# A change to a kernel

A Trainium2 kernel in raw Bass for eight cores. Each change is traced through the code before it is run; then its result is given, and at the end why.

## The inputs

From the reference program:

~~~python
kernel_name = 'mk_sandwich_d1_jaxref_4096_87aedc'
def setup_inputs(seed: int = 0):
    np.random.seed(seed)
    _w = jnp.asarray
    def _L0_attn_setup():
        import jax, jax.numpy as jnp
        import numpy as np
        BLOCK_H = 32
        BLOCK_W = 32
        N_FEAT = 4096
        K_FEAT = 4096
        key = jax.random.key(seed)
        k1, k2, k3 = jax.random.split(key, 3)
        data = jax.random.normal(k1, (4, 1024, K_FEAT), dtype=jnp.float32)
        weight = jax.random.normal(k2, (N_FEAT, K_FEAT), dtype=jnp.float32) * 0.02
        nb, kb = (N_FEAT // BLOCK_H, K_FEAT // BLOCK_W)
        block_pattern = jax.random.randint(k3, (nb, kb), 0, 2, dtype=jnp.int32)
        mask = jnp.repeat(jnp.repeat(block_pattern, BLOCK_H, axis=0), BLOCK_W, axis=1)
        return {'data': data, 'weight': weight, 'mask': mask}
    _L0_attn_in = _L0_attn_setup()
    def _L0_ffn_setup():
        import jax, jax.numpy as jnp
        import numpy as np
        N_EXPERTS = 28
        TOP_K = 2
        RANK = 8
        LORA_ALPHA = 16
        SCALING = LORA_ALPHA / RANK
        TEMP = 1.0
        key = jax.random.key(seed)
        ks = jax.random.split(key, 5)
        B, S, D_IN, D_OUT = (4, 2048, 4096, 4096)
        x = jax.random.normal(ks[0], (B, S, D_IN), dtype=jnp.float32)
        base_W = jax.random.normal(ks[1], (D_OUT, D_IN), dtype=jnp.float32) * (1.0 / np.sqrt(D_IN))
        gate_W = jax.random.normal(ks[2], (N_EXPERTS, D_IN), dtype=jnp.float32) * (1.0 / np.sqrt(D_IN))
        lora_A = jax.random.normal(ks[3], (N_EXPERTS, RANK, D_IN), dtype=jnp.float32) * (1.0 / np.sqrt(D_IN))
        lora_B = jax.random.normal(ks[4], (N_EXPERTS, D_OUT, RANK), dtype=jnp.float32) * 0.01
        return {'x': x, 'base_W': base_W, 'gate_W': gate_W, 'lora_A': lora_A, 'lora_B': lora_B}
    _L0_ffn_in = _L0_ffn_setup()
    _d = {
        "L0_attn_data": _L0_attn_in["data"],
        "L0_attn_weight": _L0_attn_in["weight"],
        "L0_attn_mask": _L0_attn_in["mask"],
        "L0_ffn_base_W": _L0_ffn_in["base_W"],
        "L0_ffn_gate_W": _L0_ffn_in["gate_W"],
        "L0_ffn_lora_A": _L0_ffn_in["lora_A"],
        "L0_ffn_lora_B": _L0_ffn_in["lora_B"],
    }
    _x0 = _d["L0_attn_data"]
    _d["L0_attn_data"] = jax.random.normal(jax.random.fold_in(jax.random.key(seed), 1), (1, 16384, 4096), dtype=_x0.dtype)
    del _x0
    return _d
~~~

## The kernel

This version passes the check below. Parts that the changes do not touch are left out, as marked.

~~~python
import numpy as np
import ml_dtypes
import concourse.bass as bass
import concourse.mybir as mybir
from concourse.bass_utils import run_bass_kernel_spmd
F32 = mybir.dt.float32
BF16 = mybir.dt.bfloat16
I32 = mybir.dt.int32
AF = mybir.ActivationFunctionType
ALU = mybir.AluOpType
AX = mybir.AxisListType
NEG_BIG = -1e30
EPS = 1e-5
RSQRT_SEED = 1597463007.0
D = 4096
T = 2048
NT = 16
KC = 32
SW = 512
NW = 256
NE = 28
R = 8
ER = NE * R
AGW = ER + NE
SCALING = 2.0
SLOT = 16 * SW
G0 = list(range(0, 8))
G1 = list(range(8, 16))
ALL = G0 + G1
BANKS = 8
class Job:
    def __init__(self, n0, nw, col, pieces, tiles, sub=4):
        self.n0 = n0
        self.nw = nw
        self.col = col
        self.pieces = pieces
        self.tiles = tiles
        self.subs = [tiles[i:i + sub] for i in range(0, len(tiles), sub)]
def jobs():
    a, b, n = [], [], 0
    for j in range(2):
        a.append(Job(j * NW, NW, j, [(n, 0, 32)], ALL))
        n += 1
    for w, tiles in ((1, ALL), (2, ALL), (3, ALL), (4, ALL), (5, G0), (6, G0),
                     (7, ALL), (6, G1), (5, G1)):
        a.append(Job(w * SW, SW, w + 1, [(n, 0, 16), (n + 1, 16, 32)], tiles))
        n += 2
    ag = [n]
    n += 1
    for w in range(7):
        b.append(Job(w * SW, SW, w, [(n, 0, 16), (n + 1, 16, 32)], G0))
        n += 2
    ag.append(n)
    n += 1
    b.append(Job(7 * SW, SW, 7, [(n, 0, 16), (n + 1, 16, 32)], ALL))
    n += 2
    for w in range(6, -1, -1):
        b.append(Job(w * SW, SW, w, [(n, 0, 16), (n + 1, 16, 32)], G1,
                     sub=1 if w == 0 else 4))
        n += 2
    return a, ag, b
JA, AG_ITEM, JB = jobs()
NCA = 9
NCB = 8
def steps():
    for t in range(4):
        yield "tp", None, [t]
        yield "a", JA[0], [t]
    for t in range(4):
        yield "a", JA[1], [t]
    for t in range(4, NT):
        yield "tp", None, [t]
        yield "a", JA[0], [t]
        yield "a", JA[1], [t]
    for job in JA[2:]:
        for sub in job.subs:
            yield "a", job, sub
    for t in G0:
        yield "h", 0, [t]
    for job in JB[:7]:
        for sub in job.subs:
            yield "b", job, sub
    for t in G1:
        yield "h", 1, [t]
    for job in JB[7:]:
        for sub in job.subs:
            yield "b", job, sub
class Count:
    def __init__(self):
        self.unit_free = []
        self.out_of = {}
        self.store_of = {}
        self.sub_done = {}
        self.item_free = {}
        self.jobs_out = {}
        ev = hu = m = first = 0
        for kind, job, tiles in steps():
            if kind == "tp":
                for _ in range(4):
                    ev += 1
                    self.unit_free.append(("ev", ev))
            elif kind == "h":
                hu += 1
                self.unit_free.append(("hu", hu))
                if tiles[0] in (G0[-1], G1[-1]):
                    self.item_free[AG_ITEM[job]] = ("hs", hu)
# ... lines 107 to 120 left out
CNT = Count()
# ... lines 122 to 129 left out
    ag = agf.reshape(KC, 128, AGW).transpose(1, 0, 2)
# ... lines 131 to 142 left out
def build(nc, io):
    x_ap, xp_ap, y_ap = io["x"], io["xp"], io["y"]
    wtn, wtw, mk, bw = io["wtn"], io["wtw"], io["mk"], io["bw"]
    ag, lb, id_ap = io["ag"], io["lb"], io["id"]
    stg = {"a": nc.dram_tensor("stga", [NT, 128, D], BF16).ap(),
           "b": nc.dram_tensor("stgb", [NT, 128, D], BF16).ap()}
    x1s = nc.dram_tensor("x1s", [NT, 128, D], BF16).ap()
    from contextlib import ExitStack
    st_ = ExitStack()
    sb = lambda name, shape, dt: st_.enter_context(nc.sbuf_tensor(name, shape, dt))
    sem = lambda name: st_.enter_context(nc.semaphore(name))
    pair = lambda n: [sem(n + "0"), sem(n + "1")]
    xT = sb("xT", [128, NT * D], BF16)
    ring = sb("ring", [128, 3 * SLOT], BF16)
    misc = sb("misc", [128, 12288], BF16)
    evs = sb("evs", [128, 2 * 1024], BF16)
    reg = sb("reg", [128, 4096], BF16)
    hfb = sb("hfb", [128, 512], BF16)
    ident = sb("ident", [128, 128], BF16)
    acol = sb("acol", [128, NT * NCA], F32)
    qcol = sb("qcol", [128, NT * NCA], F32)
    bm = sb("bm", [128, 128], F32)
    msum = sb("msum", [128, 128], F32)
    bst = sb("bst", [128, 48], F32)
    sst = sb("sst", [128, 576], F32)
    ps = [st_.enter_context(nc.psum_tensor(f"ps{i}", [128, 512], F32))
          for i in range(BANKS)]
    off = {}
    cur = 0
    for name, n in (("mv", 2), ("v1", 4), ("hv", 4), ("t4", 4), ("r0", NT),
                    ("nm0", NT), ("asum", 4), ("qsum", 4), ("mu", 4),
                    ("rA", NT), ("mrA", NT), ("r1", 1), ("rB", NT),
                    ("mrB", NT), ("lg", 4 * NE), ("m8", 32), ("i1", 8),
                    ("i2", 8), ("z1", NE), ("z2", NE), ("k1", 4 * NE),
                    ("k2", 4 * NE)):
        off[name] = cur
        cur += n
    assert cur <= 576
    gx = sb("gx", [128, 64], F32)
    goff = {"d": 0, "e": 4, "o": 8, "p1": 12, "p2": 16, "t": 20, "c1": 24,
            "c2": 28, "t3": 32}
    def S(name, i=0, n=1):
        return sst[:, off[name] + i:off[name] + i + n]
    def G(name, i=0, n=1):
        return gx[:, goff[name] + i:goff[name] + i + n]
    def slot(t):
        return xT[:, t * D:(t + 1) * D]
    def lhsT(t, k):
        return xT[:, t * D + k * 128:t * D + (k + 1) * 128]
    def slot3(t):
        return slot(t).rearrange("p (k z) -> p k z", k=KC, z=128)
    def wslot(item, n=SLOT):
        b = (item % 3) * SLOT
        return ring[:, b:b + n]
    def xset(t):
        return t % 2 if t < 12 else 0
    def xprev(t):
        return t - 2 if t < 12 else (10 if t == 12 else t - 1)
    def xuse(t):
        return t // 2 if t < 12 else t - 12 + 6
    def xf(t):
        if xset(t) == 0:
            return misc[:, 0:8192].bitcast(F32)
        return xT[:, 12 * D:14 * D].bitcast(F32)
    def xn(t):
        return misc[:, 8192:12288] if xset(t) == 0 else slot(14)
    hb = misc[:, 8192:12288]
    def xr(n):
        b = n % 4
        return misc[:, b * 2048:(b + 1) * 2048].bitcast(F32)
    def mpiece(q):
        return reg[:, (q % 2) * 2048:(q % 2 + 1) * 2048]
    def hbt(g):
        return reg[:, 0:2048] if g == 0 else misc[:, 0:2048]
    def lbt(j):
        return reg[:, 2048 + (j % 2) * 1024:2048 + (j % 2 + 1) * 1024]
    def fz(t):
        return slot(4 * (t % 2))
    def fx(t):
        return slot(4 * (t % 2) + 1)
    def fo(t):
        b = 4 * (t % 2) + 2
        return xT[:, b * D:(b + 2) * D].bitcast(F32)
    s_w = [sem(f"s_w{i}") for i in range(3)]
    s_m = pair("s_m"); s_lb = pair("s_lb"); s_x = pair("s_x")
    s_st = pair("s_st"); s_id = sem("s_id")
    s_y = [sem(f"s_y{i}") for i in range(2)]
    s_xr = [sem(f"s_xr{i}") for i in range(4)]
    s_x1w = pair("s_x1w"); s_hT = pair("s_hT"); s_hb = pair("s_hb")
    s_z = pair("s_z"); s_fx = pair("s_fx"); s_out = pair("s_out")
    c_tp = sem("c_tp"); c_mm = sem("c_mm"); c_hs = sem("c_hs")
    c_ra = sem("c_ra"); c_ev = sem("c_ev"); c_hu = sem("c_hu")
    c_xn = sem("c_xn"); c_r0 = sem("c_r0"); c_mr = sem("c_mr")
    c_wm = sem("c_wm"); c_v = sem("c_v"); c_x1 = sem("c_x1")
    c_h = sem("c_h"); c_hf = sem("c_hf"); c_d = sem("c_d")
    c_e = sem("c_e"); c_y = sem("c_y")
    free_sem = {"ev": c_ev, "hu": c_hu, "hs": c_hs, "ra": c_ra, "mm": c_mm}
    def wait_bank(eng, u):
        if u >= BANKS:
            what, n = CNT.unit_free[u - BANKS]
            eng.wait_ge(free_sem[what], n)
    def wait_store(eng, d):
        for e in (d, d - 1):
            if e >= 0:
                eng.wait_ge(s_st[e % 2], 16 * (e // 2 + 1))
    def wait_use(eng, pr, n):
        eng.wait_ge(pr[n % 2], 16 * (n // 2 + 1))
    NPIECE = 64
    with nc.Block() as block:
        @block.gpsimd
        def _(g):
            def mask_of(q0, n):
                for q in range(q0, q0 + n):
                    if q >= 2:
                        g.wait_ge(c_mr, q - 1)
                    g.dma_start(mpiece(q), mk[q // 8][:, (q % 8) * 2048:
                                                      (q % 8 + 1) * 2048]
                                ).then_inc(s_m[q % 2], 16)
            def weights(item, dst, src):
                if item >= 3:
                    what, n = CNT.item_free[item - 3]
                    g.wait_ge(free_sem[what], n)
                g.dma_start(dst, src).then_inc(s_w[item % 3], 16)
            def a_piece(job, h):
                item = job.pieces[h][0]
                if job.nw == NW:
                    src = wtn[job.n0 // NW]
                else:
                    src = wtw[job.n0 // SW - 1][h]
                weights(item, wslot(item), src)
            def b_job(j):
                job = JB[j]
                w = job.n0 // SW
                if j >= 2:
                    before = JB[j - 2]
                    g.wait_ge(c_mm, CNT.jobs_out["b", before.n0,
                                                 before.tiles[-1]])
                else:
                    g.wait_ge(c_mr, NPIECE)
                g.dma_start(lbt(j), lb[w]).then_inc(s_lb[j % 2], 16)
                for h in range(2):
                    item = job.pieces[h][0]
                    weights(item, wslot(item), bw[w][h])
            mask_of(0, 4)
            a_piece(JA[0], 0)
            mask_of(4, 4)
            a_piece(JA[1], 0)
            mask_of(8, 8)
            a_piece(JA[2], 0)
            made = 16
            for j in range(2, len(JA)):
                if made < NPIECE:
                    mask_of(made, 8)
                    made += 8
                a_piece(JA[j], 1)
                if j + 1 < len(JA):
                    a_piece(JA[j + 1], 0)
            weights(AG_ITEM[0], wslot(AG_ITEM[0], KC * AGW), ag)
            for j in range(7):
                b_job(j)
            weights(AG_ITEM[1], wslot(AG_ITEM[1], KC * AGW), ag)
            for j in range(7, len(JB)):
                b_job(j)
        @block.sync
        def _(sy):
            sy.dma_start(ident[:], id_ap).then_inc(s_id, 16)
            for t in range(NT):
                if t >= 2:
                    sy.wait_ge(c_xn, xprev(t) + 1)
                sy.dma_start(xf(t), xp_ap[t * 128:(t + 1) * 128, :]
                             ).then_inc(s_x[xset(t)], 16)
            def load_y(t):
                wait_store(sy, CNT.store_of["a", t])
                sy.dma_start(slot(t), stg["a"][t]).then_inc(s_y[t % 2], 16)
            def load_xr(t, c):
                n = t * 4 + c
                if n >= 4:
                    sy.wait_ge(c_x1, n - 3)
                sy.dma_start(xr(n), x_ap[t * 128:(t + 1) * 128,
                                         c * 1024:(c + 1) * 1024]
                             ).then_inc(s_xr[n % 4], 16)
            def between(tiles):
                for t in tiles[:2]:
                    load_y(t)
                for c in range(4):
                    load_xr(tiles[0], c)
                for t in tiles:
                    if t + 1 in tiles:
                        for c in range(4):
                            load_xr(t + 1, c)
                    sy.wait_ge(c_x1, 4 * (t + 1))
                    sy.dma_start(x1s[t], slot(t)).then_inc(s_x1w[t % 2], 16)
                    if t + 2 in tiles:
                        load_y(t + 2)
                    sy.wait_ge(c_h, t + 1)
                    wait_use(sy, s_x1w, t)
                    for q in range(2):
                        sy.dma_start(
                            slot3(t)[:, 16 * q:16 * (q + 1), :],
                            hb[:, 2048 * q:2048 * (q + 1)].rearrange(
                                "t (k z) -> t k z", k=16, z=128),
                            transpose=True).then_inc(s_hT[t % 2], 16)
            def gates(g, tiles):
                for t in tiles:
                    sy.wait_ge(c_hf, t + 1)
                    i = t % 8
                    sy.dma_start(
                        hbt(g).rearrange("p (k z) -> p k z", k=2, z=1024)[
                            :, :, i * 128:(i + 1) * 128],
                        hfb[:, (t % 2) * 256:(t % 2 + 1) * 256].rearrange(
                            "t (k z) -> t k z", k=2, z=128),
                        transpose=True).then_inc(s_hb[t % 2], 16)
            between(G0)
            gates(0, G0)
            between(G1)
            gates(1, G1)
            def load_final(t):
                if t == 0:
                    wait_store(sy, CNT.store_of["b", G0[-1]])
                wait_store(sy, CNT.store_of["b", t])
                if t >= 2:
                    sy.wait_ge(c_y, 2 * (t - 1))
                sy.dma_start(fz(t), stg["b"][t]).then_inc(s_z[t % 2], 16)
                sy.dma_start(fx(t), x1s[t]).then_inc(s_fx[t % 2], 16)
            load_final(0)
            load_final(1)
            for t in range(NT):
                for q in range(2):
                    sy.wait_ge(c_y, 2 * t + q + 1)
                    sy.dma_start(y_ap[t * 128:(t + 1) * 128,
                                      q * 2048:(q + 1) * 2048],
                                 fo(t)[:, q * 2048:(q + 1) * 2048]
                                 ).then_inc(s_out[t % 2], 16)
                if t + 2 < NT:
                    load_final(t + 2)
            sy.wait_ge(s_out[0], 32 * (NT // 2))
            sy.wait_ge(s_out[1], 32 * (NT // 2))
        @block.tensor
        def _(pe):
            u = 0
            hs = 0
            seen = set()
            def bank(n):
                return ps[n % BANKS]
            def piece_ready(kind, item):
                if item in seen:
                    return
                seen.add(item)
                if kind == "a":
                    pe.wait_ge(c_wm, item + 1)
                else:
                    pe.wait_ge(s_w[item % 3], 16 * (item // 3 + 1))
            def token_ready(kind, t):
                if (kind, t) in seen:
                    return
                seen.add((kind, t))
                if kind == "a":
                    pe.wait_ge(c_ev, tp_done[t])
                else:
                    pe.wait_ge(s_hT[t % 2], 32 * (t // 2 + 1))
            tp_done = {}
            n = 0
            for kind, job, tiles in steps():
                if kind == "tp":
                    n += 4
                    tp_done[tiles[0]] = n
                elif kind != "h":
                    n += len(tiles)
            for kind, job, tiles in steps():
                if kind == "tp":
                    t = tiles[0]
                    if t == 0:
                        pe.wait_ge(s_id, 16)
                    pe.wait_ge(c_xn, t + 1)
                    for q in range(4):
                        wait_bank(pe, u)
                        for k in range(8):
                            ins = pe.transpose(
                                bank(u)[:].bitcast(BF16)[:, k * 128:(k + 1) * 128],
                                xn(t)[:, (8 * q + k) * 128:(8 * q + k + 1) * 128],
                                ident[:])
                        ins.then_inc(c_tp, 1)
                        u += 1
                elif kind == "h":
                    t = tiles[0]
                    piece_ready("h", AG_ITEM[job])
                    token_ready("b", t)
                    wait_bank(pe, u)
                    w = wslot(AG_ITEM[job])
                    for k in range(KC):
                        ins = pe.matmul(bank(u)[:, 0:AGW], lhsT(t, k),
                                        w[:, k * AGW:(k + 1) * AGW],
                                        start=(k == 0), stop=(k == KC - 1))
                    ins.then_inc(c_hs, 1)
                    u += 1
                else:
# ... lines 439 to 441 left out
                    for h, (item, k0, k1) in enumerate(job.pieces):
                        last = h == len(job.pieces) - 1
                        piece_ready(kind, item)
                        w = wslot(item)
                        for i, t in enumerate(tiles):
                            b = bank(u + i)
                            if h == 0:
                                token_ready(kind, t)
                                wait_bank(pe, u + i)
                            for k in range(k0, k1):
                                ins = pe.matmul(
# ... lines 453 to 456 left out
                            if last and low:
                                wait_use(pe, s_lb, j)
                                if ("g", t) not in seen:
                                    seen.add(("g", t))
                                    pe.wait_ge(s_hb[t % 2], 16 * (t // 2 + 1))
                                for c in range(2):
                                    z = c * 1024 + (t % 8) * 128
                                    ins = pe.matmul(
# ... lines 465 to 467 left out
                            if last:
                                ins.then_inc(c_mm, 1)
                            elif tiles[-1] == job.tiles[-1] and t == tiles[-1]:
                                ins.then_inc(c_ra, 1)
                    u += len(tiles)
        @block.scalar
        def _(sc):
            u = 0
            tp = 0
            m = 0
            ev = 0
            for kind, job, tiles in steps():
                if kind == "tp":
                    t = tiles[0]
                    sc.wait_ge(c_r0, t + 1)
                    if t >= 2:
                        sc.wait_ge(c_tp, 4 * (xprev(t) + 1))
                    sc.activation(xn(t), xf(t), AF.Identity,
                                  bias=S("nm0", t), scale=S("r0", t)
                                  ).then_inc(c_xn, 1)
                    for q in range(4):
                        tp += 1
                        sc.wait_ge(c_tp, tp)
                        sc.activation(slot(t)[:, q * 1024:(q + 1) * 1024],
                                      ps[u % BANKS][:].bitcast(BF16), AF.Copy
                                      ).then_inc(c_ev, 1)
                        ev += 1
                        u += 1
                elif kind == "h":
                    t = tiles[0]
                    if t % 4 == 3:
                        sc.wait_ge(c_d, t // 4 + 1)
                        sc.activation(G("e", 0, 4), G("d", 0, 4), AF.Exp
                                      ).then_inc(c_e, 1)
                    u += 1
                else:
                    for t in tiles:
# ... lines 505 to 507 left out
                        m += 1
                        sc.wait_ge(c_mm, m)
                        if half == 0 and d >= 2:
                            wait_use(sc, s_st, d - 2)
                        e0 = (d % 2) * 1024 + half * 512
                        p = ps[u % BANKS][:, 0:job.nw]
                        sc.activation(evs[:, e0:e0 + job.nw], p, AF.Copy,
                                      accum_out=acol[:, col:col + 1])
                        sc.activation(p, p, AF.Square,
                                      accum_out=qcol[:, col:col + 1]
                                      ).then_inc(c_ev, 1)
                        ev += 1
                        u += 1
# ... lines 521 to 528 left out
                        else:
                            dst = stg[kind][first[1]:t + 1, :,
                                            job.n0:job.n0 + job.nw].transpose(
                                                [1, 0, 2])
                        sc.wait_ge(c_ev, ev)
                        sc.dma_start(dst, src).then_inc(s_st[d % 2], 16)
        @block.vector
        def _(v):
            nv = {"n": 0}
            def vf(ins):
                ins.then_inc(c_v, 1)
                nv["n"] += 1
            def vw():
                v.wait_ge(c_v, nv["n"])
            def rsqrt(out, n):
                vw()
                vf(v.tensor_scalar(S("hv", 0, n), S("v1", 0, n), -0.5, None,
                                   ALU.mult))
                vf(v.tensor_scalar(out.bitcast(I32), S("v1", 0, n).bitcast(I32),
                                   -0.5, RSQRT_SEED, ALU.mult, ALU.add))
                for _ in range(3):
                    vw()
                    vf(v.tensor_tensor(S("t4", 0, n), out, out, ALU.mult))
                    vw()
                    vf(v.tensor_tensor(S("t4", 0, n), S("t4", 0, n),
                                       S("hv", 0, n), ALU.mult))
                    vw()
                    vf(v.scalar_tensor_tensor(out, S("t4", 0, n), 1.5, out,
                                              ALU.add, ALU.mult))
            def mask_of(q0, n):
                for q in range(q0, q0 + n):
                    v.wait_ge(s_m[q % 2], 16 * (q // 2 + 1))
                    v.tensor_reduce(msum[:, 2 * q:2 * q + 2],
                                    mpiece(q).rearrange("p (b z) -> p b z",
                                                        b=2, z=1024),
                                    AX.X, ALU.add).then_inc(c_mr, 1)
                v.wait_ge(c_mr, q0 + n)
                vf(v.tensor_scalar(bm[:, 2 * q0:2 * (q0 + n)],
                                   msum[:, 2 * q0:2 * (q0 + n)], 0.0, None,
                                   ALU.is_gt))
            def masked(job, h):
                item, k0, k1 = job.pieces[h]
                w3 = wslot(item).rearrange("p (k n) -> p k n", k=k1 - k0,
                                           n=job.nw)
                vw()
                v.wait_ge(s_w[item % 3], 16 * (item // 3 + 1))
                nb = job.nw // 32
                for b in range(nb):
                    c = job.n0 // 32 + b
                    ins = v.tensor_scalar(w3[:, :, b * 32:(b + 1) * 32],
                                          w3[:, :, b * 32:(b + 1) * 32],
                                          bm[:, c:c + 1], None, ALU.mult)
                ins.then_inc(c_wm, 1)
            def token_stats(t):
                v.wait_ge(s_x[xset(t)], 16 * (xuse(t) + 1))
                for c in range(8):
                    vf(v.bn_stats(bst[:, 6 * c:6 * c + 6],
                                  xf(t)[:, 512 * c:512 * (c + 1)]))
                vw()
                vf(v.bn_aggr(S("mv", 0, 2), bst[:]))
                vw()
                vf(v.tensor_scalar(S("v1"), S("mv", 1), EPS, None, ALU.add))
                rsqrt(S("r0", t), 1)
                vw()
                v.scalar_tensor_tensor(S("nm0", t), S("mv", 0), -1.0,
                                       S("r0", t), ALU.mult, ALU.mult
                                       ).then_inc(c_r0, 1)
            def out_stats(kind, tiles, nc_, rname, mname):
                v.wait_ge(c_ev, CNT.sub_done[kind, tiles[-1]])
                t0 = tiles[0]
                a3 = acol[:, t0 * NCA:(t0 + 4) * NCA].rearrange(
                    "p (t c) -> p t c", t=4, c=NCA)[:, :, 0:nc_]
                q3 = qcol[:, t0 * NCA:(t0 + 4) * NCA].rearrange(
                    "p (t c) -> p t c", t=4, c=NCA)[:, :, 0:nc_]
                vf(v.tensor_reduce(S("asum", 0, 4), a3, AX.X, ALU.add))
                vf(v.tensor_reduce(S("qsum", 0, 4), q3, AX.X, ALU.add))
                vw()
                vf(v.tensor_scalar(S("mu", 0, 4), S("asum", 0, 4), 1.0 / D,
                                   None, ALU.mult))
                vw()
                vf(v.tensor_tensor(S("t4", 0, 4), S("mu", 0, 4),
                                   S("mu", 0, 4), ALU.mult))
                vw()
                vf(v.scalar_tensor_tensor(S("v1", 0, 4), S("qsum", 0, 4),
                                          1.0 / D, S("t4", 0, 4), ALU.mult,
                                          ALU.subtract))
                vw()
                vf(v.tensor_scalar(S("v1", 0, 4), S("v1", 0, 4), 0.0, EPS,
                                   ALU.max, ALU.add))
                rsqrt(S(rname, t0, 4), 4)
                vw()
                vf(v.tensor_tensor(S(mname, t0, 4), S("mu", 0, 4),
                                   S(rname, t0, 4), ALU.mult))
                vw()
            def between(t):
                if t % 4 == 0:
                    out_stats("a", list(range(t, t + 4)), NCA, "rA", "mrA")
                wait_use(v, s_y, t)
                y = slot(t)
                for c in range(4):
                    n = 4 * t + c
                    v.wait_ge(s_xr[n % 4], 16 * (n // 4 + 1))
                    vf(v.tensor_scalar(xr(n), xr(n), S("mrA", t), None,
                                       ALU.subtract))
                    vw()
                    yc = y[:, 1024 * c:1024 * (c + 1)]
                    v.scalar_tensor_tensor(yc, yc, S("rA", t), xr(n), ALU.mult,
                                           ALU.add).then_inc(c_x1, 1)
                    v.wait_ge(c_x1, n + 1)
                    for e in range(2):
                        vf(v.bn_stats(bst[:, 12 * c + 6 * e:12 * c + 6 * e + 6],
                                      yc[:, 512 * e:512 * (e + 1)]))
                vw()
                vf(v.bn_aggr(S("mv", 0, 2), bst[:]))
                vw()
                vf(v.tensor_scalar(S("v1"), S("mv", 1), EPS, None, ALU.add))
                rsqrt(S("r1"), 1)
                vw()
                if t >= 1:
                    v.wait_ge(s_hT[(t - 1) % 2], 32 * ((t - 1) // 2 + 1))
                v.tensor_scalar(hb, y, S("mv", 0), S("r1"), ALU.subtract,
                                ALU.mult).then_inc(c_h, 1)
            def unit_of_h():
                out, n = {}, 0
                for kind, job, tiles in steps():
                    if kind == "h":
                        out[tiles[0]] = n
                    n += 4 if kind == "tp" else len(tiles)
                return out
            hu = unit_of_h()
            def gates(tiles):
# ... lines 660 to 683 left out
                v.tensor_tensor(G("d", 0, 4).unsqueeze(2), m3[:, :, 1:2],
                                m3[:, :, 0:1], ALU.subtract).then_inc(c_d, 1)
                v.wait_ge(c_e, tiles[0] // 4 + 1)
                vf(v.tensor_scalar(G("o", 0, 4), G("e", 0, 4), 1.0, None,
# ... lines 688 to 702 left out
                for i, t in enumerate(tiles):
# ... lines 704 to 707 left out
                    vf(v.scalar_tensor_tensor(S("k1", i * NE, NE),
                                              S("k1", i * NE, NE), G("c1", i),
                                              S("k2", i * NE, NE), ALU.mult,
                                              ALU.add))
                    vw()
                    if t >= 2:
                        wait_use(v, s_hb, t - 2)
                    z = (t % 2) * 256
                    v.tensor_tensor(
                        hfb[:, z:z + ER].rearrange("p (e r) -> p e r", e=NE,
                                                   r=R),
                        p[:, 0:ER].rearrange("p (e r) -> p e r", e=NE, r=R),
                        S("k1", i * NE, NE).unsqueeze(2).to_broadcast(
                            [128, NE, R]),
                        ALU.mult).then_inc(c_hu, 1)
                    v.wait_ge(c_hu, t + 1)
                    vf(v.tensor_copy(hfb[:, z + ER:z + 256], G("t3", 0, 32)))
                    vw()
                    v.tensor_copy(G("o", 0, 1), G("p1", 0, 1)).then_inc(c_hf, 1)
            def final(t):
                if t % 4 == 0:
                    out_stats("b", list(range(t, t + 4)), NCB, "rB", "mrB")
                wait_use(v, s_fx, t)
                if t >= 2:
                    v.wait_ge(s_out[t % 2], 32 * (t // 2))
                for q in range(2):
                    r = slice(2048 * q, 2048 * (q + 1))
                    vf(v.tensor_scalar(fo(t)[:, r], fx(t)[:, r], S("mrB", t),
                                       None, ALU.subtract))
                    if q == 0:
                        wait_use(v, s_z, t)
                    vw()
                    v.scalar_tensor_tensor(fo(t)[:, r], fz(t)[:, r],
                                           S("rB", t), fo(t)[:, r], ALU.mult,
                                           ALU.add).then_inc(c_y, 1)
            vf(v.memset(S("i1", 0, 8), NEG_BIG))
            vf(v.memset(S("i2", 0, 8), NEG_BIG))
            vf(v.memset(gx[:], 0.0))
            token_stats(0)
            mask_of(0, 4)
            token_stats(1)
# ... lines 749 to 767 left out
                    made += 8
            masked(JA[8], 1)
            masked(JA[9], 0)
            for t in range(4):
                between(t)
            masked(JA[9], 1)
            between(4)
            masked(JA[10], 0)
            between(5)
            between(6)
            masked(JA[10], 1)
            between(7)
            gates(G0[0:4])
            gates(G0[4:8])
            for t in G1:
                between(t)
            gates(G1[0:4])
            gates(G1[4:8])
            for t in ALL:
                final(t)
    st_.close()
    return nc
def kernel(L0_attn_data, L0_attn_weight, L0_attn_mask, L0_ffn_base_W,
# ... lines 791 to 806 left out
    io["x"] = nc.dram_tensor("x", [T, D], F32, kind="ExternalInput").ap()
    io["xp"] = nc.dram_tensor("xp", [T, D], F32, kind="ExternalInput").ap()
    io["y"] = nc.dram_tensor("y", [T, D], F32, kind="ExternalOutput").ap()
    for nm, dt_ in (("wtn", F32), ("wtw", F32), ("mk", I32), ("bw", F32),
                    ("ag", F32), ("lb", F32), ("id", BF16)):
        io[nm] = nc.dram_tensor(nm, list(host[nm].shape), dt_,
# ... lines 813 to 824 left out
~~~

## The check

Each version is built for the chip and then run in the instruction-level simulator with its race detector on. The run must end, and the outputs must be finite and agree with the reference within bounds. A version can fail by a data race, a semaphore race, a deadlock, NaN or inf, wrong values, a read of memory that it has not written, or a refusal by the build. The simulator fills memory that was never written with NaN and refuses most reads of bytes that still belong to an earlier tile.

## Change 1, to the kernel above

~~~diff
--- before.py
+++ after.py
@@ -41,48 +41,66 @@
     for j in range(2):
         a.append(Job(j * NW, NW, j, [(n, 0, 32)], ALL))
         n += 1
-    for w, tiles in ((1, ALL), (2, ALL), (3, ALL), (4, ALL), (5, G0), (6, G0),
-                     (7, ALL), (6, G1), (5, G1)):
+    for w, tiles in ((1, ALL), (2, ALL), (3, ALL), (4, G0), (5, G0), (6, G0),
+                     (7, ALL), (6, G1), (5, G1), (4, G1)):
         a.append(Job(w * SW, SW, w + 1, [(n, 0, 16), (n + 1, 16, 32)], tiles))
         n += 2
     ag = [n]
     n += 1
-    for w in range(7):
-        b.append(Job(w * SW, SW, w, [(n, 0, 16), (n + 1, 16, 32)], G0))
-        n += 2
-    ag.append(n)
-    n += 1
-    b.append(Job(7 * SW, SW, 7, [(n, 0, 16), (n + 1, 16, 32)], ALL))
-    n += 2
-    for w in range(6, -1, -1):
-        b.append(Job(w * SW, SW, w, [(n, 0, 16), (n + 1, 16, 32)], G1,
-                     sub=1 if w == 0 else 4))
+    for w, tiles in ((0, G0), (1, G0), (2, G0), (3, ALL), (4, ALL), (5, ALL),
+                     (6, ALL), (7, ALL), (2, G1), (1, G1), (0, G1)):
+        if w == 3:
+            ag.append(n)
+            n += 1
+        b.append(Job(w * SW, SW, w, [(n, 0, 16), (n + 1, 16, 32)], tiles,
+                     sub=1 if (w, tiles) == (0, G1) else 4))
         n += 2
     return a, ag, b
 JA, AG_ITEM, JB = jobs()
 NCA = 9
 NCB = 8
+BEHIND = {2: [0], 3: [1], 4: [2], 5: [3, 4], 6: [5], 7: [6, 7]}
 def steps():
+    yield "tp", None, [0]
     for t in range(4):
-        yield "tp", None, [t]
+        yield "tp", None, [t + 1]
         yield "a", JA[0], [t]
     for t in range(4):
         yield "a", JA[1], [t]
     for t in range(4, NT):
-        yield "tp", None, [t]
+        if t + 1 < NT:
+            yield "tp", None, [t + 1]
         yield "a", JA[0], [t]
         yield "a", JA[1], [t]
-    for job in JA[2:]:
+    for job in JA[2:8]:
         for sub in job.subs:
             yield "a", job, sub
+    for sub in JA[8].subs[:2]:
+        yield "a", JA[8], sub
+    n = 0
+    for job in JA[8:]:
+        for sub in job.subs[-2:]:
+            yield "a", job, sub
+            for t in BEHIND.get(n, []):
+                yield "th", None, [t]
+            n += 1
     for t in G0:
         yield "h", 0, [t]
-    for job in JB[:7]:
-        for sub in job.subs:
+    n = 0
+    for job in JB[:4]:
+        for sub in job.subs[:2]:
+            if job is JB[0]:
+                yield "tg", None, sub
             yield "b", job, sub
+            for t in BEHIND.get(n, []):
+                yield "th", None, [t + 8]
+            n += 1
     for t in G1:
         yield "h", 1, [t]
-    for job in JB[7:]:
+    for sub in JB[3].subs[2:]:
+        yield "tg", None, sub
+        yield "b", JB[3], sub
+    for job in JB[4:]:
         for sub in job.subs:
             yield "b", job, sub
 class Count:
@@ -93,12 +111,19 @@
         self.sub_done = {}
         self.item_free = {}
         self.jobs_out = {}
+        self.rows_done = {}
         ev = hu = m = first = 0
         for kind, job, tiles in steps():
-            if kind == "tp":
+            if kind in ("tp", "th"):
                 for _ in range(4):
                     ev += 1
                     self.unit_free.append(("ev", ev))
+                self.rows_done[kind, tiles[0]] = ev
+            elif kind == "tg":
+                ev += 1
+                self.unit_free.append(("ev", ev))
+                for t in tiles:
+                    self.rows_done[kind, t] = ev
             elif kind == "h":
                 hu += 1
                 self.unit_free.append(("hu", hu))
@@ -157,27 +182,27 @@
     misc = sb("misc", [128, 12288], BF16)
     evs = sb("evs", [128, 2 * 1024], BF16)
     reg = sb("reg", [128, 4096], BF16)
-    hfb = sb("hfb", [128, 512], BF16)
+    hfb = sb("hfb", [128, 1024], BF16)
     ident = sb("ident", [128, 128], BF16)
     acol = sb("acol", [128, NT * NCA], F32)
     qcol = sb("qcol", [128, NT * NCA], F32)
     bm = sb("bm", [128, 128], F32)
     msum = sb("msum", [128, 128], F32)
     bst = sb("bst", [128, 48], F32)
-    sst = sb("sst", [128, 576], F32)
+    sst = sb("sst", [128, 584], F32)
     ps = [st_.enter_context(nc.psum_tensor(f"ps{i}", [128, 512], F32))
           for i in range(BANKS)]
     off = {}
     cur = 0
-    for name, n in (("mv", 2), ("v1", 4), ("hv", 4), ("t4", 4), ("r0", NT),
+    for name, n in (("mv", 4), ("v1", 4), ("hv", 4), ("t4", 4), ("r0", NT),
                     ("nm0", NT), ("asum", 4), ("qsum", 4), ("mu", 4),
-                    ("rA", NT), ("mrA", NT), ("r1", 1), ("rB", NT),
+                    ("rA", NT), ("mrA", NT), ("r1", 2), ("rB", NT),
                     ("mrB", NT), ("lg", 4 * NE), ("m8", 32), ("i1", 8),
                     ("i2", 8), ("z1", NE), ("z2", NE), ("k1", 4 * NE),
                     ("k2", 4 * NE)):
         off[name] = cur
         cur += n
-    assert cur <= 576
+    assert cur <= 584
     gx = sb("gx", [128, 64], F32)
     goff = {"d": 0, "e": 4, "o": 8, "p1": 12, "p2": 16, "t": 20, "c1": 24,
             "c2": 28, "t3": 32}
@@ -206,9 +231,9 @@
         return xT[:, 12 * D:14 * D].bitcast(F32)
     def xn(t):
         return misc[:, 8192:12288] if xset(t) == 0 else slot(14)
-    hb = misc[:, 8192:12288]
+    NXR = 6
     def xr(n):
-        b = n % 4
+        b = n % NXR
         return misc[:, b * 2048:(b + 1) * 2048].bitcast(F32)
     def mpiece(q):
         return reg[:, (q % 2) * 2048:(q % 2 + 1) * 2048]
@@ -227,14 +252,14 @@
     s_m = pair("s_m"); s_lb = pair("s_lb"); s_x = pair("s_x")
     s_st = pair("s_st"); s_id = sem("s_id")
     s_y = [sem(f"s_y{i}") for i in range(2)]
-    s_xr = [sem(f"s_xr{i}") for i in range(4)]
-    s_x1w = pair("s_x1w"); s_hT = pair("s_hT"); s_hb = pair("s_hb")
+    s_xr = [sem(f"s_xr{i}") for i in range(NXR)]
+    s_x1w = pair("s_x1w"); c_tg = sem("c_tg")
     s_z = pair("s_z"); s_fx = pair("s_fx"); s_out = pair("s_out")
     c_tp = sem("c_tp"); c_mm = sem("c_mm"); c_hs = sem("c_hs")
     c_ra = sem("c_ra"); c_ev = sem("c_ev"); c_hu = sem("c_hu")
     c_xn = sem("c_xn"); c_r0 = sem("c_r0"); c_mr = sem("c_mr")
     c_wm = sem("c_wm"); c_v = sem("c_v"); c_x1 = sem("c_x1")
-    c_h = sem("c_h"); c_hf = sem("c_hf"); c_d = sem("c_d")
+    c_h = sem("c_h"); c_d = sem("c_d")
     c_e = sem("c_e"); c_y = sem("c_y")
     free_sem = {"ev": c_ev, "hu": c_hu, "hs": c_hs, "ra": c_ra, "mm": c_mm}
     def wait_bank(eng, u):
@@ -298,10 +323,10 @@
                 if j + 1 < len(JA):
                     a_piece(JA[j + 1], 0)
             weights(AG_ITEM[0], wslot(AG_ITEM[0], KC * AGW), ag)
-            for j in range(7):
+            for j in range(3):
                 b_job(j)
             weights(AG_ITEM[1], wslot(AG_ITEM[1], KC * AGW), ag)
-            for j in range(7, len(JB)):
+            for j in range(3, len(JB)):
                 b_job(j)
         @block.sync
         def _(sy):
@@ -316,46 +341,27 @@
                 sy.dma_start(slot(t), stg["a"][t]).then_inc(s_y[t % 2], 16)
             def load_xr(t, c):
                 n = t * 4 + c
-                if n >= 4:
-                    sy.wait_ge(c_x1, n - 3)
+                if n >= NXR:
+                    sy.wait_ge(c_x1, n - NXR + 1)
                 sy.dma_start(xr(n), x_ap[t * 128:(t + 1) * 128,
                                          c * 1024:(c + 1) * 1024]
-                             ).then_inc(s_xr[n % 4], 16)
+                             ).then_inc(s_xr[n % NXR], 16)
             def between(tiles):
                 for t in tiles[:2]:
                     load_y(t)
-                for c in range(4):
-                    load_xr(tiles[0], c)
+                    if t == tiles[0]:
+                        for c in range(4):
+                            load_xr(t, c)
                 for t in tiles:
                     if t + 1 in tiles:
                         for c in range(4):
                             load_xr(t + 1, c)
+                    if t + 2 in tiles:
+                        load_y(t + 2)
                     sy.wait_ge(c_x1, 4 * (t + 1))
                     sy.dma_start(x1s[t], slot(t)).then_inc(s_x1w[t % 2], 16)
-                    if t + 2 in tiles:
-                        load_y(t + 2)
-                    sy.wait_ge(c_h, t + 1)
-                    wait_use(sy, s_x1w, t)
-                    for q in range(2):
-                        sy.dma_start(
-                            slot3(t)[:, 16 * q:16 * (q + 1), :],
-                            hb[:, 2048 * q:2048 * (q + 1)].rearrange(
-                                "t (k z) -> t k z", k=16, z=128),
-                            transpose=True).then_inc(s_hT[t % 2], 16)
-            def gates(g, tiles):
-                for t in tiles:
-                    sy.wait_ge(c_hf, t + 1)
-                    i = t % 8
-                    sy.dma_start(
-                        hbt(g).rearrange("p (k z) -> p k z", k=2, z=1024)[
-                            :, :, i * 128:(i + 1) * 128],
-                        hfb[:, (t % 2) * 256:(t % 2 + 1) * 256].rearrange(
-                            "t (k z) -> t k z", k=2, z=128),
-                        transpose=True).then_inc(s_hb[t % 2], 16)
             between(G0)
-            gates(0, G0)
             between(G1)
-            gates(1, G1)
             def load_final(t):
                 if t == 0:
                     wait_store(sy, CNT.store_of["b", G0[-1]])
@@ -396,30 +402,39 @@
                 if (kind, t) in seen:
                     return
                 seen.add((kind, t))
-                if kind == "a":
-                    pe.wait_ge(c_ev, tp_done[t])
-                else:
-                    pe.wait_ge(s_hT[t % 2], 32 * (t // 2 + 1))
-            tp_done = {}
-            n = 0
+                pe.wait_ge(c_ev, CNT.rows_done["tp" if kind == "a" else "th", t])
+            def turn_gated(n, tiles):
+                pe.wait_ge(c_hu, tiles[-1] + 1)
+                wait_bank(pe, n)
+                for i in range(4):
+                    for c in range(2):
+                        z = (c * 4 + i) * 128
+                        ins = pe.transpose(
+                            bank(n)[:].bitcast(BF16)[:, z:z + 128],
+                            hfb[:, i * 256 + c * 128:i * 256 + (c + 1) * 128],
+                            ident[:])
+                ins.then_inc(c_tg, 1)
+            gated = None
             for kind, job, tiles in steps():
-                if kind == "tp":
-                    n += 4
-                    tp_done[tiles[0]] = n
-                elif kind != "h":
-                    n += len(tiles)
-            for kind, job, tiles in steps():
-                if kind == "tp":
+                if kind == "tg":
+                    gated = (u, tiles)
+                    u += 1
+                elif kind in ("tp", "th"):
                     t = tiles[0]
-                    if t == 0:
-                        pe.wait_ge(s_id, 16)
-                    pe.wait_ge(c_xn, t + 1)
+                    if kind == "tp":
+                        if t == 0:
+                            pe.wait_ge(s_id, 16)
+                        pe.wait_ge(c_xn, t + 1)
+                        rows = xn(t)
+                    else:
+                        pe.wait_ge(c_h, t + 1)
+                        rows = slot(t)
                     for q in range(4):
                         wait_bank(pe, u)
                         for k in range(8):
                             ins = pe.transpose(
                                 bank(u)[:].bitcast(BF16)[:, k * 128:(k + 1) * 128],
-                                xn(t)[:, (8 * q + k) * 128:(8 * q + k + 1) * 128],
+                                rows[:, (8 * q + k) * 128:(8 * q + k + 1) * 128],
                                 ident[:])
                         ins.then_inc(c_tp, 1)
                         u += 1
@@ -443,6 +458,9 @@
                         last = h == len(job.pieces) - 1
                         piece_ready(kind, item)
                         w = wslot(item)
+                        if last and gated:
+                            turn_gated(*gated)
+                            gated = None
                         for i, t in enumerate(tiles):
                             b = bank(u + i)
                             if h == 0:
@@ -458,7 +476,7 @@
                                 wait_use(pe, s_lb, j)
                                 if ("g", t) not in seen:
                                     seen.add(("g", t))
-                                    pe.wait_ge(s_hb[t % 2], 16 * (t // 2 + 1))
+                                    pe.wait_ge(c_ev, CNT.rows_done["tg", t])
                                 for c in range(2):
                                     z = c * 1024 + (t % 8) * 128
                                     ins = pe.matmul(
@@ -476,15 +494,29 @@
             tp = 0
             m = 0
             ev = 0
+            def normalised(t):
+                sc.wait_ge(c_r0, t + 1)
+                if t >= 2:
+                    sc.wait_ge(c_tp, 4 * (xprev(t) + 1))
+                sc.activation(xn(t), xf(t), AF.Identity, bias=S("nm0", t),
+                              scale=S("r0", t)).then_inc(c_xn, 1)
+            normalised(0)
+            tg = 0
             for kind, job, tiles in steps():
-                if kind == "tp":
+                if kind == "tg":
+                    tg += 1
+                    sc.wait_ge(c_tg, tg)
+                    z = (tiles[0] % 8) * 128
+                    sc.activation(
+                        hbt(tiles[0] // 8).rearrange("p (k z) -> p k z", k=2,
+                                                     z=1024)[:, :, z:z + 512],
+                        ps[u % BANKS][:].bitcast(BF16).rearrange(
+                            "p (k z) -> p k z", k=2, z=512),
+                        AF.Copy).then_inc(c_ev, 1)
+                    ev += 1
+                    u += 1
+                elif kind in ("tp", "th"):
                     t = tiles[0]
-                    sc.wait_ge(c_r0, t + 1)
-                    if t >= 2:
-                        sc.wait_ge(c_tp, 4 * (xprev(t) + 1))
-                    sc.activation(xn(t), xf(t), AF.Identity,
-                                  bias=S("nm0", t), scale=S("r0", t)
-                                  ).then_inc(c_xn, 1)
                     for q in range(4):
                         tp += 1
                         sc.wait_ge(c_tp, tp)
@@ -493,6 +525,8 @@
                                       ).then_inc(c_ev, 1)
                         ev += 1
                         u += 1
+                    if kind == "tp" and t + 1 < NT:
+                        normalised(t + 1)
                 elif kind == "h":
                     t = tiles[0]
                     if t % 4 == 3:
@@ -627,7 +661,7 @@
                 y = slot(t)
                 for c in range(4):
                     n = 4 * t + c
-                    v.wait_ge(s_xr[n % 4], 16 * (n // 4 + 1))
+                    v.wait_ge(s_xr[n % NXR], 16 * (n // NXR + 1))
                     vf(v.tensor_scalar(xr(n), xr(n), S("mrA", t), None,
                                        ALU.subtract))
                     vw()
@@ -639,21 +673,24 @@
                         vf(v.bn_stats(bst[:, 12 * c + 6 * e:12 * c + 6 * e + 6],
                                       yc[:, 512 * e:512 * (e + 1)]))
                 vw()
-                vf(v.bn_aggr(S("mv", 0, 2), bst[:]))
-                vw()
-                vf(v.tensor_scalar(S("v1"), S("mv", 1), EPS, None, ALU.add))
-                rsqrt(S("r1"), 1)
-                vw()
-                if t >= 1:
-                    v.wait_ge(s_hT[(t - 1) % 2], 32 * ((t - 1) // 2 + 1))
-                v.tensor_scalar(hb, y, S("mv", 0), S("r1"), ALU.subtract,
+                vf(v.bn_aggr(S("mv", 2 * (t % 2), 2), bst[:]))
+                vw()
+                vf(v.tensor_scalar(S("v1"), S("mv", 2 * (t % 2) + 1), EPS, None,
+                                   ALU.add))
+                rsqrt(S("r1", t % 2), 1)
+                vw()
+            def rows(t):
+                wait_use(v, s_x1w, t)
+                v.tensor_scalar(slot(t), slot(t), S("mv", 2 * (t % 2)),
+                                S("r1", t % 2), ALU.subtract,
                                 ALU.mult).then_inc(c_h, 1)
             def unit_of_h():
                 out, n = {}, 0
                 for kind, job, tiles in steps():
                     if kind == "h":
                         out[tiles[0]] = n
-                    n += 4 if kind == "tp" else len(tiles)
+                    n += (4 if kind in ("tp", "th") else
+                          1 if kind == "tg" else len(tiles))
                 return out
             hu = unit_of_h()
             def gates(tiles):
@@ -710,9 +747,9 @@
                                               S("k2", i * NE, NE), ALU.mult,
                                               ALU.add))
                     vw()
-                    if t >= 2:
-                        wait_use(v, s_hb, t - 2)
-                    z = (t % 2) * 256
+                    if t >= 4:
+                        v.wait_ge(c_tg, t // 4)
+                    z = (t % 4) * 256
                     v.tensor_tensor(
                         hfb[:, z:z + ER].rearrange("p (e r) -> p e r", e=NE,
                                                    r=R),
@@ -720,10 +757,6 @@
                         S("k1", i * NE, NE).unsqueeze(2).to_broadcast(
                             [128, NE, R]),
                         ALU.mult).then_inc(c_hu, 1)
-                    v.wait_ge(c_hu, t + 1)
-                    vf(v.tensor_copy(hfb[:, z + ER:z + 256], G("t3", 0, 32)))
-                    vw()
-                    v.tensor_copy(G("o", 0, 1), G("p1", 0, 1)).then_inc(c_hf, 1)
             def final(t):
                 if t % 4 == 0:
                     out_stats("b", list(range(t, t + 4)), NCB, "rB", "mrB")
@@ -742,7 +775,7 @@
                                            ALU.add).then_inc(c_y, 1)
             vf(v.memset(S("i1", 0, 8), NEG_BIG))
             vf(v.memset(S("i2", 0, 8), NEG_BIG))
-            vf(v.memset(gx[:], 0.0))
+            vf(v.memset(hfb[:], 0.0))
             token_stats(0)
             mask_of(0, 4)
             token_stats(1)
@@ -768,19 +801,34 @@
                     made += 8
             masked(JA[8], 1)
             masked(JA[9], 0)
-            for t in range(4):
-                between(t)
+            between(0)
+            between(1)
+            rows(0)
             masked(JA[9], 1)
+            between(2)
+            rows(1)
+            masked(JA[10], 0)
+            between(3)
+            rows(2)
             between(4)
-            masked(JA[10], 0)
+            rows(3)
+            masked(JA[10], 1)
+            masked(JA[11], 0)
             between(5)
+            rows(4)
             between(6)
-            masked(JA[10], 1)
+            rows(5)
+            masked(JA[11], 1)
             between(7)
+            rows(6)
+            rows(7)
             gates(G0[0:4])
             gates(G0[4:8])
             for t in G1:
                 between(t)
+                if t > G1[0]:
+                    rows(t - 1)
+            rows(G1[-1])
             gates(G1[0:4])
             gates(G1[4:8])
             for t in ALL:
~~~

### Trace

1. The diff in order.
- `jobs`: w4 is split into G0 and G1, so JA has 12 jobs (items 0 to 21). AG_ITEM is 22 and 29. JB has w3 to w7 over ALL.
- `steps`: `tp` runs one token ahead. New kinds `th` (4 units) and `tg` (1 unit) appear, placed by `BEHIND`.
- `Count`: `rows_done`, with `th` and `tg` counted in `ev`.
- Space: `hfb` grows to 1024 columns, `sst` to 584, with `mv` and `r1` doubled. `hb` is gone. `xr` has six slots over `misc`, with six semaphores.
- Semaphores: `c_tg` is new; `s_hT`, `s_hb` and `c_hf` are removed.
- gpsimd: AG_ITEM[1] is loaded after three b jobs.
- sync: `load_y` is earlier; both DMA transposes and their waits are removed.
- tensor: `th` transposes `slot(t)`; `turn_gated` transposes `hfb` before the last piece of a sub.
- scalar: `normalised(t+1)` runs ahead; `tg` is evacuated to `hbt`.
- vector: `between` is split from `rows`; `gates` waits on `c_tg`; memset moves from `gx` to `hfb`; the mask and row order is new.

2. Space in `sst`: the names sum to 16 (mv to t4) + 32 + 12 + 32 + 2 + 32 + 112 + 32 + 16 + 56 + 112 + 112 = 566 ≤ 584. The assert holds. The other growth is `hfb`, 1 KiB per partition.

3. `tp` ahead. First trips: tp0, tp1, JA0[0], tp2, JA0[1]. Scalar runs `normalised(0)`, evacuates tp0, then `normalised(1)`. Could xn(2) overwrite xn(0) under the PE? `sc.wait_ge(c_tp, 4 * (xprev(t) + 1))` gives 4, so tp0 is complete. At t=12, xprev is 10 and the wait is 44; at t=13 it is 52; at t=15 it is 60. Slots 12 and 13 hold xf(11) until `normalised(11)`, which precedes the tp12 evacuation. Tile 14's evacuation replaces xn(11), whose PE reads ended at `c_tp` 48. These accesses are ordered.

4. sync `between` and `s_y` sharing. Does `load_y(2)` go out while `load_y(0)` is in flight on `s_y[0]`? In trip t=0, `load_xr(1, 2)` is n=6 and waits `c_x1` ≥ 1. That increment follows the vector's `wait_use(v, s_y, 0)`, so y(0) has landed. Trip 1 reaches n=11, waiting `c_x1` ≥ 6, which lies beyond y(1). For G1, n=38 waits 33, beyond y(8). Each completion count is met before reuse, as the Trainium skill's "DMA: Bandwidth & Descriptors" requires of DMAs sharing a semaphore.

5. `xr` with six slots: n waits `c_x1` ≥ n−5, so n−6 has been consumed. Slots 4 and 5 now cover the old xn area; `load_y(0)` first waits on a tile 0 store that follows the projections. `s_x1w`: store t+2 is issued after between(t+2), and rows(t) is placed before that (between 0, 1, rows 0, between 2, rows 1, up to between 7, rows 6, rows 7). The parity halves of `mv` and `r1` follow the same order.

6. Masks against `th`. JA9's items are 16 and 17. Item 17 is masked after rows(0), which needs stores and stats of G0 ending with JA8's first two subs, already finished. Then th0 needs `c_h` ≥ 1, present. Item 19 waits for item 16 (first halves of JA9), reached after th0. Item 21 waits for item 18, reached after th2, and rows(2) is already done. th3 and th4 need rows(4), placed before `masked(JA[11], 1)`. th5 needs rows(5), also before it. No cycle here. In place, quarter q of `th` reads columns 1024q to 1024q+1023, and only those are then rewritten by scalar, after `c_tp`.

7. The G0 gate stage, by units. Let tile 0's `h` be unit U. The eight `h` units are U to U+7 and take all eight banks. `Count` gives unit U+i the release ("hu", i+1). Next, `yield "tg", None, sub` takes U+8, and JB[0] with tiles 0 to 3 takes U+9 to U+12.

8. PE side. At `tg` it only records `gated = (u, tiles)` and advances u. In the `b` step, h=0 runs tiles i=0 to 3, each with `wait_bank(pe, u + i)`:
- U+9 needs release of U+1, `c_hu` ≥ 2.
- U+10 needs 3.
- U+11 needs 4.
- U+12 needs release of U+4, `c_hu` ≥ 5.
Only afterwards, at h=1, does `if last and gated:` call `turn_gated`, whose last transpose does `ins.then_inc(c_tg, 1)`. So the first `c_tg` increment comes after PE has seen `c_hu` = 5.

9. Vector side. `gates(G0[0:4])` has no `c_tg` wait and raises `c_hu` to 4. `gates(G0[4:8])` at t=4 meets `if t >= 4: v.wait_ge(c_tg, t // 4)`, that is `c_tg` ≥ 1, before the `tensor_tensor` carrying `.then_inc(c_hu, 1)`. So the fifth `c_hu` comes after the first `c_tg`.

10. Is there another way out? `c_hu` is incremented only in `gates`, in tile order, and `c_tg` only in `turn_gated`. The left-out lines of `gates` stand before the printed loop tail, and the left-out PE lines precede the piece loop; the printed `u` bookkeeping agrees with `Count`. Scalar's second `c_d` wait is met, since `c_d` is raised before the tile loop. Scalar then stops at `sc.wait_ge(c_tg, 1)`. PE waits for `c_hu` 5, vector for `c_tg` 1: a closed cycle independent of timing.

11. Remaining places. The memset of `hfb` covers columns 224 to 255, which replaces the dropped copy of `t3` zeros. `hbt(1)` lies over `xr` slot 0, last used by n=60, before the G1 gates. `fx` reads `x1s`, whose stores now reach sync through rows, `c_h`, PE and the b stores. Group G1 would meet a different layout: h, then `tg` with JB[3], the same shape, hence the same cycle again.

12. Weighing. The prefetch, row and store orderings close. The one fault found is certain on every schedule: PE's bank for JB[0]'s fourth tile waits on tile 4's gate, while tile 4's gate waits on the transposition that PE issues only after that tile. The forecast is a hang in the first gate stage, before any output is produced.

Verdict before the run: it deadlocks (chance of passing: 3 in 100).

### Result

The version deadlocked.

~~~text
DeadlockException: Deadlock detected!
simulate(): machine quiescent with 5 timeline(s) still parked — deadlock:
  Core 0: DVE waits for PE, PE waits for DVE.
  Core 0: DVE is stuck at I-15200 (EventSemaphore, just before kernel.py:753): c_tg (Sem122) is 0 and must be >= 1. PE I-6689 (Matmult, kernel.py:412) would add 1, but comes 27 instructions after I-6662, where PE is stuck; 3 more instructions would add to it.
  Core 0: PE is stuck at I-6662 (EventSemaphore, just before kernel.py:470): c_hu (Sem134) is 4 and must be >= 5. DVE I-15201 (TensorTensor, kernel.py:753) would add 1, but comes 1 instruction after I-15200, where DVE is stuck; 11 more instructions would add to it.
  Core 0: SP is stuck at I-432 (EventSemaphore, just before kernel.py:346): c_x1 (Sem140) is 32 and must be >= 33. DVE I-15259 (TensorScalarPtr, kernel.py:669) would add 1, but comes 59 instructions after I-15200, where DVE is stuck; 31 more instructions would add to it.
  Core 0: ACT is stuck at I-12755 (EventSemaphore, just before kernel.py:510): c_tg (Sem122) is 0 and must be >= 1. PE I-6689 (Matmult, kernel.py:412) would add 1, but comes 27 instructions after I-6662, where PE is stuck; 3 more instructions would add to it.
  Core 0: PL is stuck at I-225 (EventSemaphore, just before kernel.py:290): c_ra (Sem132) is 10 and must be >= 11. PE I-6837 (Matmult, kernel.py:470) would add 1, but comes 175 instructions after I-6662, where PE is stuck; 10 more instructions would add to it.
~~~

## Trying a fix

Steps 8 to 10 found this: PE at `c_hu` 4 of 5, DVE and ACT at `c_tg` 0 of 1; SP and PL follow. `turn_gated` must precede the fourth tile's `wait_bank`, where `c_hu` 4 suffices. The same edit mends G1.

~~~diff
--- before.py
+++ after.py
@@ -459,10 +459,10 @@
                         piece_ready(kind, item)
                         w = wslot(item)
-                        if last and gated:
-                            turn_gated(*gated)
-                            gated = None
                         for i, t in enumerate(tiles):
                             b = bank(u + i)
                             if h == 0:
+                                if gated and t == tiles[-1]:
+                                    turn_gated(*gated)
+                                    gated = None
                                 token_ready(kind, t)
                                 wait_bank(pe, u + i)
~~~

Before the turn, tiles 0 to 2 need only `c_hu` 2 to 4, and the turn needs 4. Its increment frees DVE, which supplies 5. The second turn needs 8, by then reachable; G1 repeats this with 12, 13 and 16. No space or count changes, and open sums lie in other banks. The remaining risk is an ordering fault that the hang hid in the G1 stage, where JB[3] spans the gate, or in the final stage. Chance of passing: 80 in 100.

The patched version passed the check.

The pass confirms that the moved turn breaks the cycle and that G1 and the final stage hold in the simulator; the patched version was not run on a chip. The patch cures the fault. It gives up the fourth tile's first-piece matmuls ahead of the turn; the tiles before it already demand the same `c_hu`, so no gate wait is added. The one hunk serves both groups, and no other printed place needs mending.

## Why change 1 failed

The rule is the code's own order: each engine meets its waits in program order, so an increment must not stand behind a wait that needs what the increment releases. Before the change, `hfb` was turned by DMAs from sync, and the vector engine waited for tile t−2's transpose on `s_hb`. Sync needed only `c_hf`, never a PE bank. A chip would hang too: the Trainium skill's "Debugging Trainium Hangs" names unsatisfiable semaphore waits as a cause. Not run there.

The trace in hindsight. The forecast of the trace was right. Steps 7 to 9 decided it. One phrase of step 1 is false: `BEHIND` places only `th`, while `tg` is yielded by itself before the subs of JB[0] and before the last two subs of JB[3]; steps 7 and 11 place it rightly, and the forecast does not rest on the phrase. Step 10 is false in saying that the left-out PE lines precede the piece loop: only lines 439 to 441 do, while 453 to 456 and 465 to 467 lie inside it. The forecast does not need this, since the messages show PE parked at the wait for `c_hu` 5 ahead of the first turn. Step 5's statement about `load_y(0)` and step 6's item releases rest partly on the left-out lines of `Count`. The result settles the scalar guess of step 10: ACT is parked on `c_tg`. Step 11's repeat of the cycle in G1 was never reached in the failing run; it follows from the code, since tile 12 waits for `c_tg` 3. In the patched version that wait stands, but the third turn now precedes the bank wait that needs tile 12's gate.

To carry over. When a PE step that frees a buffer is delayed behind matmuls that wait for banks, compare the highest release count those waits demand with the count the producer can reach before it waits for that buffer. Here eight gates shared four places, and the fifth release was demanded first.
